# A change to a kernel

A Trainium2 kernel in raw Bass. Each change is traced through the code before it is run; then its result is given, and at the end why.

## The inputs

From the reference program:

~~~python
kernel_name = 'mk_adj_resnorm_d2_adj_r2_73db6b'
~~~

The reference program's inputs, by name, type and shape:

~~~text
x: float32 [8, 1024, 256]
adj: float32 [1024, 1024]
L0_gnn_Wq: float32 [256, 256]
L0_gnn_Wk: float32 [256, 256]
L0_gnn_Wv: float32 [256, 256]
L1_gnn_Wq: float32 [256, 256]
L1_gnn_bq: float32 [256]
L1_gnn_Wk: float32 [256, 256]
L1_gnn_bk: float32 [256]
L1_gnn_Wv: float32 [256, 256]
L1_gnn_bv: float32 [256]
L1_gnn_Wo: float32 [256, 256]
L1_gnn_bo: float32 [256]
~~~

## The kernel

This version passes the check below. Parts that the changes do not touch are left out, as marked.

~~~python
from contextlib import ExitStack
import numpy as np
import concourse.bass as bass
from concourse import mybir
ALU = mybir.AluOpType
ACT = mybir.ActivationFunctionType
F32 = mybir.dt.float32
F32R = mybir.dt.float32r
B, N, D, H = 8, 1024, 256, 8
HD = D // H
P = 128
C = D // P
T = N // P
HALF = 512
TH = HALF // P
HPG = P // HD
HG = H // HPG
GQ = 256
QT = GQ // P
UPG = QT * HPG
GROUPS = HG * (N // GQ)
UNITS = GROUPS * UPG
MASK = 1.0e9
EPS = 1e-5
QSCALE = -1.0 / float(np.sqrt(np.float32(HD)))
RING = 6
SUMS, COLS = 6, 7
WO_BANK = (COLS, COLS, 1, SUMS)
TURN_AT = 6
NRING = 3
ADJ = 4
def job_list():
    jobs = [(("xT", c, q), "dve") for q in range(2) for c in range(C)]
    jobs += [(("G", 0, m), "dve") for m in range(C)]
    jobs += [(("v0", p), "dve") for p in range(T // 2)]
    jobs += [(("rel", 0, m), "dve") for m in range(T)]
    jobs += [(("G", 1, m), "dve") for m in range(C)]
    jobs += [(("out", 0, t), "dve") for t in range(TH)]
    jobs += [(("rel", 1, m), "dve") for m in range(TURN_AT)]
    jobs += [(("x1T", 0, c), "dve") for c in range(C)]
    jobs += [(("rel", 1, m), "dve") for m in range(TURN_AT, T)]
    jobs += [(("qk", 0, w), "act") for w in range(2)]
    jobs += [(("out", 1, t), "dve") for t in range(TH)]
    jobs += [(("qk", 0, 2), "act"), (("v1", 0, 0), "dve")]
    jobs += [(("x1T", 1, c), "dve") for c in range(C)]
    jobs += [(("v1", 0, 1), "dve")]
    jobs += [(("qk", 1, w), "act") for w in range(2)]
    jobs += [(("v1", 1, p), "dve") for p in range(TH // 2)]
    jobs += [(("qk", h, w), "act") for h, w in ((1, 2), (0, 3), (1, 3))]
    return jobs
JOBS = job_list()
CUT = [name for name, _ in JOBS if name[0] in ("xT", "G", "v0", "rel", "x1T")]
QK_ORDER = [name[1:] for name, _ in JOBS if name[0] == "qk"]
INDEX = {name: i for i, (name, _) in enumerate(JOBS)}
DRAINS = {e: sum(1 for _, x in JOBS if x == e) for e in ("act", "dve")}
FIRST_BANK = (4 - (len(JOBS) - 2)) % RING
def bank(name):
    return (INDEX[name] + FIRST_BANK) % RING
def filled(name):
    return INDEX[name] + 1
def drained(name):
    i = INDEX[name]
    e = JOBS[i][1]
    return e, sum(1 for _, x in JOBS[:i + 1] if x == e)
def cut_high(name):
    return CUT.index(name) + 1
def act_copies_second(u):
    g, r = divmod(u, UPG)
    return r == 3 or (g >= 6 and r == 2)
def out_bank(g):
    return SUMS if g < GROUPS - 1 else 0
def unit(u):
    g, r = divmod(u, UPG)
    hg, qp = divmod(g, N // GQ)
    qi, j = divmod(r, HPG)
    return g, hg, qp * GQ, qi, j
def build(nc, x, adj, wq0, wk0, wv0, wq1, bq1, wk1, bk1, wv1, bv1, wo1, bo1, out):
    with ExitStack() as ctx:
        def sb(name, shape, dt=F32):
            return ctx.enter_context(nc.sbuf_tensor(name, shape, dt))
        def sem(name):
            return ctx.enter_context(nc.semaphore(name))
        PS = ctx.enter_context(nc.psum_tensor("PS", [P, 8, HALF], F32))
        def overlay(size, *sets):
            found = []
            for one in sets:
                with ExitStack() as place:
                    for name, shape, dt in one:
                        found.append(place.enter_context(nc.sbuf_tensor(name, shape, dt)))
            sb(sets[0][0][0] + "_place", [P, size])
            return found
# ... lines 92 to 100 left out
        ident = sb("ident", [P, P])
        ones = sb("ones", [P, HD])
        pick = sb("pick", [P, 1])
        mhalf = sb("mhalf", [P, T])
# ... lines 105 to 107 left out
        x1 = sb("x1", [P, T, D])
        qhi = QO = sb("QO", [P, HG, N])
        qlo = sb("qlo", [P, HG, N])
        k0 = sb("k0", [P, 2, N])
        QS = sb("QS", [P, 2, HPG, GQ])
        KS0 = sb("KS0", [P, HPG, N])
        vs, v0h = overlay(T * D, [("vs", [P, T, D], F32)], [("v0h", [P, T, D], F32R)])
        KS1, adjr, sq, rf = overlay(
            HPG * N,
            [("KS1", [P, HPG, N], F32)],
            [("adjr", [P, ADJ, HALF], F32),
             ("sq", [P, 2, HALF], F32),
             ("rf", [P, 2, HALF], F32)])
        pt, nr, rel, xT, v0l, k1, G, x1Ta, _, x1Tb = overlay(
            2 * HPG * T * GQ + NRING * N,
            [("pt", [P, 2, HPG, T, GQ], F32), ("nr", [P, NRING, N], F32)],
            [("rel", [P, 2, T, HALF], F32R),
             ("xT", [P, 2, C, N], F32R),
# ... lines 126 to 129 left out
            [("before_x1Tb", [P, 2 * T * HALF], F32), ("x1Tb", [P, 2, C, HALF], F32R)])
        stats = sb("stats", [P, T, 6])
        nsq = sb("nsq", [P, T])
        rnorm = sb("rnorm", [P, T])
        mv = sb("mv", [P, T, 2])
        rstd = sb("rstd", [P, T])
        shift = sb("shift", [P, T])
        least = sb("least", [P, UNITS])
        rowsum = sb("rowsum", [P, UNITS])
        rrow = sb("rrow", [P, UPG])
        v0 = (v0h, v0l)
        x1T = ((x1Ta[:], x1Tal[:]), (x1Tb[:, 0], x1Tb[:, 1]))
        sums = QO[:, HG - 1, HALF:N]
        rexp = k0[:, 0, 0:QT * P].rearrange("p (q j d) -> p q j d", q=QT, j=HPG)
        rT = k0[:, 1, 0:GQ]
        w0, w1in = [pt[:, 0, k, 0:6].rearrange("p (w c) d -> p w c d", c=C) for k in range(2)]
        passed = sem("passed")
        w0_in = sem("w0_in")
        w1_in = sem("w1_in")
        wo_in = sem("wo_in")
        mask_in = [sem(f"mask_in{k}") for k in range(2)]
        consts = sem("consts")
        setup_pe = sem("setup_pe")
        setup_high = sem("setup_high")
        setup_dve = sem("setup_dve")
        w1_high = sem("w1_high")
        w1_low = sem("w1_low")
        bias_ready = sem("bias_ready")
        mask_ready = sem("mask_ready")
        x_in = sem("x_in")
        adj_in = [sem(f"adj_in{k}") for k in range(ADJ)]
        bank_filled = sem("bank_filled")
        high = sem("high")
        act_drained = sem("act_drained")
        dve_drained = sem("dve_drained")
        rel_cut = sem("rel_cut")
# ... lines 166 to 170 left out
        rnorm_ready = sem("rnorm_ready")
        stat_step = sem("stat_step")
        var_ready = sem("var_ready")
        pool_step = sem("pool_step")
        rstd_ready = sem("rstd_ready")
        x1_ready = sem("x1_ready")
        x1b_ready = sem("x1b_ready")
        hi_ready = sem("hi_ready")
        lo_ready = sem("lo_ready")
        ks_in = [[sem(f"ks_in{g}{j}") for j in range(HPG)] for g in range(HG)]
        qs_in = [[sem(f"qs_in{g}{j}") for j in range(HPG)] for g in range(2)]
        scores = sem("scores")
        masked = sem("masked")
# ... lines 184 to 190 left out
        rT_filled = sem("rT_filled")
        rT_ready = sem("rT_ready")
        pv_done = sem("pv_done")
        o_ready = sem("o_ready")
        wo_filled = sem("wo_filled")
        wo_drained = sem("wo_drained")
        y_ready = sem("y_ready")
        out_done = sem("out_done")
        block = ctx.enter_context(nc.Block())
        xv = x.rearrange("b (t p) d -> b p t d", p=P)
        ov = out.rearrange("b (t p) d -> b p t d", p=P)
        adjv = adj.rearrange("(t p) n -> p t n", p=P)
        wview = lambda w: w.rearrange("(c p) e -> p c e", p=P)
        row = lambda v: v.rearrange("(a n) -> a n", a=1)
        K_LOADS = 16 * 2 * 4
        def alone(eng, signal, value):
            eng.wait_ge(signal, value)
            eng.sem_inc(passed, 1)
        def load_x(sp, b):
            sp.dma_start(xs[:], xv[bass.ds(b, 1)].rearrange("o p t d -> p (o t) d")).then_inc(x_in, 16)
        def load_adj(sp, i):
            h, m = divmod(i, T)
            sp.dma_start(adjr[:, i % ADJ], adjv[:, m, h * HALF:(h + 1) * HALF]).then_inc(adj_in[i % ADJ], 16)
        def load_k(sp, hg, cols, inc):
            for j in range(HPG):
                for r in range(4):
                    sp.dma_start((KS1 if hg else KS0)[r * HD:(r + 1) * HD, j, cols],
                                 (k1 if hg else k0)[j * HD:(j + 1) * HD, r % 2, cols]).then_inc(ks_in[hg][j], inc)
        def load_q(sp, g):
            _, hg, q0, _, _ = unit(g * UPG)
            for j in range(HPG):
                for r, src in enumerate((qhi, qhi, qlo, qlo)):
                    sp.dma_start(QS[r * HD:(r + 1) * HD, g % 2, j, :],
                                 src[j * HD:(j + 1) * HD, hg, q0:q0 + GQ]).then_inc(qs_in[g % 2][j], 16)
        def load_first_q(sp):
            for j in range(HPG):
                for r, src in enumerate((qhi, qhi, qlo, qlo)):
                    sp.dma_start(QS[r * HD:(r + 1) * HD, :, j, :],
                                 src[j * HD:(j + 1) * HD, 0, 0:2 * GQ].rearrange("p (g q) -> p g q", g=2)) \
                      .then_inc(qs_in[0][j], 16)
        @block.sync
        def _(sp):
            for w, src in enumerate((wq0, wk0, wv0)):
                sp.dma_start(w0[:, w], wview(src)).then_inc(w0_in, 16)
            for w, src in enumerate((wq1, wk1, wv1)):
                sp.dma_start(w1in[:, w], wview(src)).then_inc(w1_in, 16)
            for dst, src in ((bqc, bq1), (bkc, bk1)):
                for c in range(C):
                    sp.dma_start(dst[:, c:c + 1], src[c * P:(c + 1) * P].rearrange("(p a) -> p a", a=1)) \
                      .then_inc(w1_in, 16)
            load_x(sp, 0)
            for k in range(2):
                tiles = slice(k * TH, (k + 1) * TH)
                sp.dma_start(negmask[:, tiles], adjv[:, tiles]).then_inc(mask_in[k], 16)
            sp.dma_start(wo[:], wview(wo1)).then_inc(wo_in, 16)
            for dst, src in ((bvb, bv1), (bob, bo1)):
                sp.dma_start(dst[:], row(src).to_broadcast([P, D])).then_inc(wo_in, 16)
            for i in range(ADJ):
                load_adj(sp, i)
            with sp.Fori(0, B) as b:
                for i in range(ADJ, 2 * T):
                    h0, m0 = divmod(i - ADJ, T)
                    sp.wait_ge(dve_drained, 1 + b * DRAINS["dve"] + drained(("rel", h0, m0))[1])
                    load_adj(sp, i)
                first, second = slice(0, HALF), slice(HALF, N)
                sp.wait_ge(lo_ready, b * 4 * HG + 1)
                load_k(sp, 0, first, 16)
                sp.wait_ge(lo_ready, b * 4 * HG + 2)
                load_first_q(sp)
                sp.wait_ge(lo_ready, b * 4 * HG + QK_ORDER.index((1, 0)) + 1)
                load_k(sp, 0, second, 16)
                sp.wait_ge(lo_ready, (b + 1) * 4 * HG)
                load_k(sp, 1, slice(0, N), 32)
                sp.wait_ge(x1_ready, 1 + (b + 1) * T)
                load_x(sp, (b + 1) % B)
                for g in range(2, GROUPS):
                    sp.wait_ge(scores, 1 + b * UNITS + (g - 1) * UPG)
                    load_q(sp, g)
                sp.wait_ge(scores, 1 + (b + 1) * UNITS)
                for i in range(ADJ):
                    load_adj(sp, i)
                sp.wait_ge(y_ready, (b + 1) * T)
                sp.dma_start(ov[bass.ds(b, 1)].rearrange("o p t d -> p (o t) d"), x1[:]).then_inc(out_done, 16)
            sp.wait_ge(x_in, (B + 1) * 16)
            for k in range(ADJ):
                sp.wait_ge(adj_in[k], (B * (2 * T // ADJ) + 1) * 16)
            sp.wait_ge(out_done, 16 + B * 16)
        def inverse_deviation(pool, b, k, tiles, steps):
            pool.wait_ge(var_ready, b * 3 + k + 1)
            pool.tensor_tensor(rstd[:, tiles], mv[:, tiles, 1], eps[:, tiles], ALU.add).then_inc(pool_step, 1)
            pool.wait_ge(pool_step, steps + 1)
            return pool.tensor_tensor(rstd[:, tiles], rstd[:, tiles], mhalf[:, tiles], ALU.pow)
        @block.gpsimd
        def _(pool):
            pool.memset(ident[:], 0.0).then_inc(pool_step, 1)
            pool.memset(pick[:], 0.0).then_inc(pool_step, 1)
            for dst, value in ((ones, 1.0), (mhalf, -0.5), (eps, EPS), (minus, -1.0)):
                pool.memset(dst[:], value).then_inc(consts, 1)
            pool.wait_ge(pool_step, 2)
            pool.affine_select(out=ident[:], in_=ident[:], compare_op=ALU.not_equal, fill=1.0, base=0,
                               pattern=[[-1, P]], channel_multiplier=1).then_inc(consts, 1)
            for g in range(HPG):
                pool.affine_select(out=pick[:], in_=pick[:], compare_op=ALU.not_equal, fill=1.0,
                                   base=-g * HD, pattern=[[0, 1]], channel_multiplier=1).then_inc(pool_step, 1)
                pool.wait_ge(pool_step, 3 + g)
            pool.memset(rnorm[:], 0.0).then_inc(consts, 1)
            first = 2 + HPG
            per = 6
            with pool.Fori(0, B) as b:
                for h in range(2):
                    tiles = slice(h * TH, (h + 1) * TH)
                    pool.wait_ge(nsq_ready, b * 2 + h + 1)
                    pool.tensor_tensor(rnorm[:, tiles], nsq[:, tiles], mhalf[:, tiles], ALU.pow) \
                        .then_inc(rnorm_ready, 1)
                    inverse_deviation(pool, b, h, tiles, first + b * per + h).then_inc(rstd_ready, 1)
                    if h == 0:
                        alone(pool, rstd_ready, b * 2 + 1)
                        for t in range(2):
                            pool.tensor_scalar(x1[:, t], x1[:, t], mv[:, t, 0:1], rstd[:, t:t + 1],
                                               ALU.subtract, ALU.mult).then_inc(x1_ready, 1)
                pool.wait_ge(wo_in, 16 * 3)
                for h in range(2):
                    for t in range(h * TH, (h + 1) * TH):
                        if t == h * TH:
                            pool.wait_ge(bank_filled, b * len(JOBS) + filled(("x1T", h, C - 1)))
                        pool.tensor_tensor(x1[:, t], x1[:, t], bob[:], ALU.add).then_inc(x1b_ready, 1)
                for g in range(GROUPS):
                    pool.wait_ge(probs, b * UNITS + (g + 1) * UPG)
                    pool.tensor_tensor(rrow[:], rowsum[:, g * UPG:(g + 1) * UPG], minus[:], ALU.pow) \
                        .then_inc(rrow_ready, 1)
                    alone(pool, rT_filled, 1 + b * GROUPS + g)
                    alone(pool, rrow_ready, b * GROUPS + g + 1)
                    pool.tensor_copy(rexp, rrow[:].rearrange("p (q j a) -> p q j a", q=QT, a=1)
                                     .to_broadcast([P, QT, HPG, HD])).then_inc(rexp_ready, 1)
                steps = first + b * per + 2
                inverse_deviation(pool, b, 2, slice(0, T), steps).then_inc(pool_step, 1)
                pool.wait_ge(pool_step, steps + 2)
                pool.tensor_tensor(shift[:], mv[:, :, 0], rstd[:], ALU.mult).then_inc(pool_step, 1)
                pool.wait_ge(pool_step, steps + 3)
                pool.tensor_tensor(shift[:], shift[:], minus[:], ALU.mult).then_inc(pool_step, 1)
                alone(pool, pool_step, steps + 4)
                for t in range(T):
                    pool.tensor_scalar(x1[:, t], x1[:, t], rstd[:, t:t + 1], shift[:, t:t + 1],
                                       ALU.mult, ALU.add).then_inc(y_ready, 1)
        @block.tensor
        def _(pe):
            mm = nc.tensor.matmul
            for s in (pv_done, scores, rT_filled):
                pe.sem_inc(s, 1)
            def wait_drained(b, name):
                e, n = drained(name)
                pe.wait_ge(act_drained if e == "act" else dve_drained, 1 + b * DRAINS[e] + n)
            def start_job(b, name):
                i = INDEX[name]
                if i >= RING:
                    wait_drained(b, JOBS[i - RING][0])
                return PS[:, bank(name)]
            def three_passes(to, stationary, moving, first, final):
                for n, (r, k) in enumerate(((0, 0), (0, 1), (1, 0))):
                    last = mm(to, stationary(r), moving(k), start=first and n == 0, stop=final and n == 2)
                return last
            pe.wait_ge(consts, 6)
# ... lines 353 to 360 left out
            with pe.Fori(0, B) as b:
# ... lines 362 to 369 left out
                def project_g(h):
                    cols = slice(h * HALF, (h + 1) * HALF)
                    to = [start_job(b, ("G", h, m)) for m in range(C)]
                    for k in range(2):
                        if h == 0 and k == 1:
                            wait_drained(b, ("xT", C - 1, 0))
                        for m in range(C):
                            for c in range(C):
                                for r in range(2 - k):
                                    last = mm(to[m], A0[:, r, c, m * P:(m + 1) * P], xT[:, k, c, cols],
                                              start=(k == c == r == 0), stop=(k == 1 and c == C - 1))
                            if k == 1:
                                last.then_inc(bank_filled, 1)
# ... lines 383 to 395 left out
                def add_squares(h, m):
                    pe.wait_ge(squared, b * 2 * T + h * T + m + 1)
                    g = m % 4
                    mm(PS[g * HD:(g + 1) * HD, SUMS], ones[:], sq[:, m % 2],
                       start=(m < 4), stop=(m >= 4)).then_inc(sums_added, 1)
                def rel_tiles(h, tiles):
                    if tiles[0] == 0:
                        wait_drained(b, ("G", h, C - 1))
                    for m in tiles:
                        to = start_job(b, ("rel", h, m))
                        for c in range(C):
                            last = three_passes(to, lambda r: xT[:, r, c, m * P:(m + 1) * P],
                                                lambda k: G[:, k, c, :], c == 0, c == C - 1)
                        last.then_inc(bank_filled, 1)
                        if m >= 2:
                            add_squares(h, m - 2)
                def norm_columns(h):
                    pe.wait_ge(sums_out, b * 2 + h + 1)
                    for t in range(TH):
                        last = mm(PS[:, COLS, t:t + 1], sums[:, t * P:(t + 1) * P], pick[:],
                                  start=True, stop=True)
                    last.then_inc(cols_ready, 1)
                def out_tiles(h):
                    pe.wait_ge(rel_cut, b * 2 * T + (h + 1) * T)
                    for t in range(TH):
                        to = start_job(b, ("out", h, t))
                        for m in range(T):
                            last = three_passes(to[:, 0:D], lambda r: rel[:, r, m, t * P:(t + 1) * P],
                                                lambda k: v0[k][:, m, :], m == 0, m == T - 1)
                        last.then_inc(bank_filled, 1)
                        if t == 0:
                            norm_columns(h)
                def turn_x1(h):
                    pe.wait_ge(x1_ready, 1 + b * T + (h + 1) * TH)
                    for c in range(C):
                        to = start_job(b, ("x1T", h, c))
                        for i in range(TH):
                            last = nc.tensor.transpose(to[:, i * P:(i + 1) * P],
                                                       x1[:, h * TH + i, c * P:(c + 1) * P], ident[:])
                        last.then_inc(bank_filled, 1)
                def project_qk(h, parts):
                    for w in parts:
                        hg, q = divmod(w, 2)
                        to = start_job(b, ("qk", h, w))
                        for k in range(2):
                            if w == 0:
                                if k:
                                    wait_drained(b, ("x1T", h, C - 1))
                                else:
                                    pe.wait_ge(high, b * len(CUT) + cut_high(("x1T", h, C - 1)))
                            for c in range(C):
                                for r in range(2 - k):
                                    last = mm(to, w1[:, 0 if q else 1, r, c, hg * P:(hg + 1) * P],
                                              x1T[h][k][:, c, :], start=(k == c == r == 0),
                                              stop=(k == 1 and c == C - 1))
                        last.then_inc(bank_filled, 1)
                def values(h, pairs):
                    for p in pairs:
                        to = start_job(b, ("v1", h, p))
                        for i in range(2):
                            t = 2 * p + i
                            for c in range(C):
                                last = three_passes(to[:, i * D:(i + 1) * D],
                                                    lambda r: x1T[h][r][:, c, t * P:(t + 1) * P],
                                                    lambda k: w1[:, 2, k, c, :], c == 0, c == C - 1)
                        last.then_inc(bank_filled, 1)
# ... lines 462 to 475 left out
                out_tiles(1)
                project_qk(0, (2,))
                values(0, (0,))
                turn_x1(1)
                values(0, (1,))
                project_qk(1, (0, 1))
                values(1, (0, 1))
                project_qk(1, (2,))
                project_qk(0, (3,))
                def score(u):
                    g, hg, q0, qi, j = unit(u)
                    if u >= 2:
                        pe.wait_ge(masked, b * UNITS + u - 1)
                    if qi == 0 and g % 2 == 0:
                        pe.wait_ge(qs_in[0][j], (b * (GROUPS // 2) + g // 2 + 1) * 16 * 4)
                    if qi == 0 and g % 2 == 1 and g > 1:
                        pe.wait_ge(qs_in[1][j], (b * (GROUPS // 2 - 1) + g // 2) * 16 * 4)
                    if qi == 0 and q0 == 0:
                        pe.wait_ge(ks_in[hg][j], (b + 1) * K_LOADS)
                    for h in range(2):
                        last = mm(PS[:, 2 * (u % 2) + h], QS[:, g % 2, j, qi * P:(qi + 1) * P].bitcast(F32R),
                                  (KS1 if hg else KS0)[:, j, h * HALF:(h + 1) * HALF].bitcast(F32R),
                                  start=True, stop=True)
                    last.then_inc(scores, 1)
                def turn(u):
                    pe.wait_ge(probs, b * UNITS + u + 1)
                    for k, (free, done) in enumerate(((pt_a, turned_a), (pt_b, turned_b))):
                        pe.wait_ge(free, 1 + b * UNITS + u)
                        for i in range(TH):
                            t = k * TH + i
                            last = nc.tensor.transpose(PS[:, 4 + k, i * P:(i + 1) * P],
                                                       nr[:, u % NRING, t * P:(t + 1) * P], ident[:])
                        last.then_inc(done, 1)
                def outputs(g, t):
                    hg = unit(g * UPG)[1]
                    if t == 0:
                        pe.wait_ge(pt_a, 1 + b * UNITS + (g + 1) * UPG)
                        pe.wait_ge(pt_b, 1 + b * UNITS + (g + 1) * UPG)
                        if g < GROUPS - 1:
                            pe.wait_ge(o_ready, 1 + b * GROUPS + g)
                    for j in range(HPG):
                        h = hg * HPG + j
                        last = mm(PS[j * HD:(j + 1) * HD, out_bank(g), 0:GQ], vs[:, t, h * HD:(h + 1) * HD],
                                  pt[:, g % 2, j, t, :], start=(t == 0), stop=(t == T - 1))
                    if t == T - 1:
                        last.then_inc(pv_done, 1)
                def turn_rowsums(g):
                    pe.wait_ge(rexp_ready, b * GROUPS + g + 1)
                    pe.wait_ge(rT_ready, 1 + b * GROUPS + g)
                    for qi in range(QT):
                        last = nc.tensor.transpose(PS[:, COLS, qi * P:(qi + 1) * P],
                                                   rexp[:, qi].rearrange("p j d -> p (j d)"), ident[:])
                    last.then_inc(rT_filled, 1)
                def project_out(p):
                    if p == 0:
                        pe.wait_ge(wo_in, 16 * 3)
                    pe.wait_ge(o_ready, 1 + b * GROUPS + GROUPS // 2 + p + 1)
                    for i in range(2):
                        t = 2 * p + i
                        for c in range(C):
                            last = mm(PS[:, WO_BANK[p], i * D:(i + 1) * D], QO[:, c, t * P:(t + 1) * P],
                                      wo[:, c, :], start=(c == 0), stop=(c == C - 1))
                    last.then_inc(wo_filled, 1)
                wait_drained(b, ("qk", 1, 1))
                wait_drained(b, ("v1", 1, 0))
                score(0)
                wait_drained(b, ("v1", 1, 1))
                wait_drained(b, ("qk", 1, 2))
                score(1)
                project_qk(1, (3,))
                wait_drained(b, ("qk", 1, 3))
                for u in range(UNITS):
                    g, r = divmod(u, UPG)
                    if u + 2 < UNITS:
                        score(u + 2)
                    if g >= 6 and r == 1:
                        project_out(g - 6)
                    turn(u)
# ... lines 554 to 559 left out
                for t in range(T):
                    if t == TH:
                        pe.wait_ge(wo_drained, 1 + b * (T // 2) + 2)
                        turn_rowsums(GROUPS - 1)
                    outputs(GROUPS - 1, t)
                project_out(2)
                project_out(3)
        @block.scalar
        def _(act):
# ... lines 569 to 577 left out
            with act.Fori(0, B) as b:
                def fill_wait(name):
                    act.wait_ge(bank_filled, b * len(JOBS) + filled(name))
                    return PS[:, bank(name)]
                def high_half(dst, name):
                    act.activation(dst, fill_wait(name), ACT.Copy).then_inc(high, 1)
# ... lines 584 to 588 left out
                for p in range(T // 2):
                    high_half(v0h[:, 2 * p:2 * p + 2, :].rearrange("p t d -> p (t d)"), ("v0", p))
                def rel_high(h, tiles):
                    for m in tiles:
                        i = h * T + m
                        act.wait_ge(dve_drained, 1 + b * DRAINS["dve"] + drained(("rel", h, m))[1])
                        act.activation(rel[:, 0, m, :], rf[:, i % 2], ACT.Copy).then_inc(high, 1)
                        if i >= 2:
                            act.wait_ge(sums_added, b * 2 * T + i - 1)
                        act.activation(sq[:, i % 2], rf[:, i % 2], ACT.Square).then_inc(squared, 1)
                def move_sums(h):
                    act.wait_ge(sums_added, b * 2 * T + (h + 1) * T)
                    if h:
                        act.wait_ge(cols_ready, b * 2 + h)
                    act.activation(sums, PS[:, SUMS], ACT.Copy).then_inc(sums_out, 1)
                def high_x1T(h):
                    for c in range(C):
                        high_half(x1T[h][0][:, c, :], ("x1T", h, c))
                def drain_qk(h, parts):
                    for w in parts:
                        hg, q = divmod(w, 2)
                        n = QK_ORDER.index((h, w))
                        if n == 0:
# ... lines 612 to 614 left out
                        act.activation(rf[:, n % 2], fill_wait(("qk", h, w)), ACT.Identity,
                                       bias=(bqc if q else bkc)[:, hg:hg + 1],
                                       scale=QSCALE if q else 1.0).then_inc(act_drained, 1)
                        act.wait_ge(act_drained, 1 + b * DRAINS["act"] + drained(("qk", h, w))[1])
                        dst = qhi[:, hg] if q else (k1 if hg else k0)[:, 0]
                        act.activation(dst[:, h * HALF:(h + 1) * HALF].bitcast(F32R), rf[:, n % 2],
                                       ACT.Copy).then_inc(hi_ready, 1)
# ... lines 622 to 635 left out
                def exps(u):
                    act.wait_ge(masked, b * UNITS + u + 1)
                    act.activation(nr[:, u % NRING], nr[:, u % NRING], ACT.Exp, bias=least[:, u:u + 1],
                                   scale=-1.0, accum_out=rowsum[:, u:u + 1]).then_inc(probs, 1)
                def rowsums_out(g):
                    act.wait_ge(rT_filled, 1 + b * GROUPS + g + 1)
                    act.wait_ge(o_ready, 1 + b * GROUPS + g)
                    act.activation(rT, PS[:, COLS, 0:GQ], ACT.Copy).then_inc(rT_ready, 1)
                exps(0)
                drain_qk(1, (3,))
                exps(1)
                for u in range(UNITS):
                    g, r = divmod(u, UPG)
                    _, _, _, qi, j = unit(u)
                    if u == UPG + HPG - 1:
                        for head in range(HPG):
                            act.wait_ge(ks_in[1][head], (b + 1) * K_LOADS)
                    if r == 0 and g >= 2:
                        act.wait_ge(pv_done, 1 + b * GROUPS + g - 1)
                    act.wait_ge(turned_a, b * UNITS + u + 1)
                    act.activation(pt[:, g % 2, j, 0:TH, qi * P:(qi + 1) * P],
                                   PS[:, 4].rearrange("p (t q) -> p t q", q=P), ACT.Copy).then_inc(pt_a, 1)
                    if act_copies_second(u):
                        act.wait_ge(turned_b, b * UNITS + u + 1)
                        act.activation(pt[:, g % 2, j, TH:T, qi * P:(qi + 1) * P],
                                       PS[:, 5].rearrange("p (t q) -> p t q", q=P), ACT.Copy).then_inc(pt_b, 1)
                    if u + 2 < UNITS:
                        exps(u + 2)
                    if g >= 1 and r == 6:
                        rowsums_out(g - 1)
                rowsums_out(GROUPS - 1)
        @block.vector
        def _(dve):
            v = nc.vector
            for s in (dve_drained, pt_b, o_ready, x1_ready, wo_drained):
                dve.sem_inc(s, 1)
            dve.sem_inc(out_done, 16)
            dve.wait_ge(setup_high, 2 * C)
            for m in range(C):
                v.tensor_tensor(A0[:, 1, m, :], PS[:, m, 0:D], A0[:, 0, m, :].bitcast(F32),
                                ALU.subtract).then_inc(setup_dve, 1)
                v.tensor_tensor(wv0T[:, 1, m, :], PS[:, 2 + m, 0:D], wv0T[:, 0, m, :].bitcast(F32),
                                ALU.subtract).then_inc(setup_dve, 1)
            dve.wait_ge(w1_high, 3)
            for w in range(3):
                v.tensor_tensor(w1[:, w, 1], w1in[:, w], w1[:, w, 0].bitcast(F32), ALU.subtract) \
                    .then_inc(w1_low, 1)
            v.tensor_scalar(bqc[:], bqc[:], QSCALE, None, ALU.mult).then_inc(bias_ready, 1)
            for k in range(2):
                dve.wait_ge(mask_in[k], 16)
                tiles = slice(k * TH, (k + 1) * TH)
                v.tensor_scalar(negmask[:, tiles], negmask[:, tiles], 1.0, -MASK, ALU.subtract, ALU.mult) \
                    .then_inc(mask_ready, 1)
            dve.wait_ge(mask_ready, 2)
            with dve.Fori(0, B) as b:
                def fill_wait(name):
                    dve.wait_ge(bank_filled, b * len(JOBS) + filled(name))
                    return PS[:, bank(name)]
                def low_half(dst, hi, name):
                    dve.wait_ge(high, b * len(CUT) + cut_high(name))
                    v.tensor_tensor(dst, PS[:, bank(name)], hi.bitcast(F32), ALU.subtract) \
                        .then_inc(dve_drained, 1)
                for q in range(2):
                    for c in range(C):
                        cols = slice(q * HALF, (q + 1) * HALF)
                        low_half(xT[:, 1, c, cols], xT[:, 0, c, cols], ("xT", c, q))
                for m in range(C):
# ... lines 703 to 706 left out
                def low_x1T(h):
                    for c in range(C):
                        low_half(x1T[h][1][:, c, :], x1T[h][0][:, c, :], ("x1T", h, c))
                def mask_rel(h):
                    def cut_rel(m):
                        i = h * T + m
                        dve.wait_ge(high, b * len(CUT) + cut_high(("rel", h, m)))
                        v.tensor_tensor(rel[:, 1, m, :], rf[:, i % 2], rel[:, 0, m, :].bitcast(F32),
                                        ALU.subtract).then_inc(rel_cut, 1)
                    for m in range(T):
# ... lines 717 to 721 left out
                        v.tensor_tensor(rf[:, i % 2], fill_wait(("rel", h, m)), adjr[:, i % ADJ], ALU.mult) \
                            .then_inc(dve_drained, 1)
                        if m >= 1 and not (h == 1 and m == TURN_AT):
                            cut_rel(m - 1)
                        if h == 1 and m in (2, 3):
                            normalise([m])
                        if h == 1 and m == TURN_AT - 1:
                            cut_rel(m)
                            low_x1T(0)
                    cut_rel(T - 1)
                def norm_out(h):
                    dve.wait_ge(cols_ready, b * 2 + h + 1)
                    v.tensor_copy(nsq[:, h * TH:(h + 1) * TH], PS[:, COLS, 0:TH]).then_inc(nsq_ready, 1)
                def residual(h):
                    dve.wait_ge(rnorm_ready, b * 2 + h + 1)
                    if h == 0:
                        dve.wait_ge(out_done, 16 + b * 16)
                    for i in range(TH):
                        t = h * TH + i
                        v.scalar_tensor_tensor(out=x1[:, t], in0=fill_wait(("out", h, i))[:, 0:D],
                                               scalar=rnorm[:, t:t + 1], in1=xs[:, t], op0=ALU.mult,
                                               op1=ALU.add).then_inc(dve_drained, 1)
                        dve.wait_ge(dve_drained, 1 + b * DRAINS["dve"] + drained(("out", h, i))[1])
                        v.bn_stats(stats[:, t], x1[:, t]).then_inc(stat_step, 1)
                    alone(dve, stat_step, b * 2 * T + (h + 1) * TH)
                    for i in range(TH):
                        t = h * TH + i
                        last = v.bn_aggr(mv[:, t], stats[:, t])
                    last.then_inc(var_ready, 1)
                def normalise(tiles):
                    dve.wait_ge(rstd_ready, b * 2 + tiles[0] // TH + 1)
                    for t in tiles:
                        v.tensor_scalar(x1[:, t], x1[:, t], mv[:, t, 0:1], rstd[:, t:t + 1],
                                        ALU.subtract, ALU.mult).then_inc(x1_ready, 1)
                def cut(h, parts):
                    for w in parts:
                        hg, q = divmod(w, 2)
                        n = QK_ORDER.index((h, w))
                        cols = slice(h * HALF, (h + 1) * HALF)
                        kh = (k1 if hg else k0)
                        hi, lo = (qhi[:, hg], qlo[:, hg]) if q else (kh[:, 0], kh[:, 1])
                        dve.wait_ge(hi_ready, b * 4 * HG + n + 1)
                        v.tensor_tensor(lo[:, cols].bitcast(F32R), rf[:, n % 2], hi[:, cols], ALU.subtract) \
                            .then_inc(lo_ready, 1)
                def add_bv(h, pairs):
                    if h == 0 and pairs[0] == 0:
                        dve.wait_ge(wo_in, 16 * 3)
                    for p in pairs:
                        t = h * TH + 2 * p
                        src = fill_wait(("v1", h, p)).rearrange("p (t d) -> p t d", d=D)
                        v.tensor_tensor(vs[:, t:t + 2, :], src, bvb[:].rearrange("p (a d) -> p a d", a=1)
                                        .to_broadcast([P, 2, D]), ALU.add).then_inc(dve_drained, 1)
                mask_rel(0)
                for m in range(C):
                    low_half(G[:, 1, m, :], G[:, 0, m, :], ("G", 1, m))
                norm_out(0)
                residual(0)
                mask_rel(1)
                cut(0, (0, 1))
                norm_out(1)
                residual(1)
                normalise(range(TH, T))
                cut(0, (2,))
                add_bv(0, (0,))
                low_x1T(1)
                add_bv(0, (1,))
                cut(1, (0, 1))
                add_bv(1, (0, 1))
                def mask_scores(u):
                    _, _, q0, qi, _ = unit(u)
                    if u >= NRING:
                        dve.wait_ge(turned_b, b * UNITS + u - NRING + 1)
                    alone(dve, scores, 1 + b * UNITS + u + 1)
                    k = 2 * (u % 2)
                    v.tensor_tensor_reduce(out=nr[:, u % NRING], in0=PS[:, k:k + 2].rearrange("p k n -> p (k n)"),
                                           in1=negmask[:, q0 // P + qi], scale=1.0, scalar=3.0e38,
                                           op0=ALU.add, op1=ALU.min,
                                           accum_out=least[:, u:u + 1]).then_inc(masked, 1)
                def group_out(g):
                    _, hg, q0, _, _ = unit(g * UPG)
                    dve.wait_ge(pv_done, 1 + b * GROUPS + g + 1)
                    dve.wait_ge(rT_ready, 1 + b * GROUPS + g + 1)
                    v.tensor_tensor(QO[:, hg, q0:q0 + GQ], PS[:, out_bank(g), 0:GQ], rT, ALU.mult) \
                        .then_inc(o_ready, 1)
                def residual_out(p):
                    if p == 0:
                        dve.wait_ge(x1b_ready, (b + 1) * T)
                    dve.wait_ge(wo_filled, b * (T // 2) + p + 1)
                    dst = x1[:, 2 * p:2 * p + 2, :].rearrange("p t d -> p (t d)")
                    v.tensor_tensor(dst, PS[:, WO_BANK[p]], dst, ALU.add).then_inc(wo_drained, 1)
                def residual_stats(p, i):
                    dve.wait_ge(wo_drained, 1 + b * (T // 2) + p + 1)
                    v.bn_stats(stats[:, 2 * p + i], x1[:, 2 * p + i]).then_inc(stat_step, 1)
                mask_scores(0)
                cut(1, (2,))
                cut(0, (3,))
                mask_scores(1)
                cut(1, (3,))
                for u in range(UNITS):
                    g, r = divmod(u, UPG)
                    _, _, _, qi, j = unit(u)
                    if r == 0 and g >= 2:
                        group_out(g - 2)
                    if u + 2 < UNITS:
                        mask_scores(u + 2)
                    if u == 2 * UPG - 1:
                        for head in range(HPG):
                            dve.wait_ge(ks_in[1][head], (b + 1) * K_LOADS)
                    if not act_copies_second(u):
                        dve.wait_ge(turned_b, b * UNITS + u + 1)
                        v.tensor_copy(pt[:, g % 2, j, TH:T, qi * P:(qi + 1) * P],
                                      PS[:, 5].rearrange("p (t q) -> p t q", q=P)).then_inc(pt_b, 1)
                    if g >= 6 and r == 2:
                        residual_out(g - 6)
                    if g >= 6 and r in (4, 5):
                        residual_stats(g - 6, r - 4)
                group_out(GROUPS - 2)
                group_out(GROUPS - 1)
                for p in (2, 3):
                    residual_out(p)
                    for i in range(2):
                        residual_stats(p, i)
                    alone(dve, stat_step, b * 2 * T + T + 2 * p + 2)
                    for t in range(T - 2) if p == 2 else (T - 2, T - 1):
                        last = v.bn_aggr(mv[:, t], stats[:, t])
                last.then_inc(var_ready, 1)
_INS = ["x", "adj", "L0_gnn_Wq", "L0_gnn_Wk", "L0_gnn_Wv", "L1_gnn_Wq", "L1_gnn_bq", "L1_gnn_Wk", "L1_gnn_bk",
        "L1_gnn_Wv", "L1_gnn_bv", "L1_gnn_Wo", "L1_gnn_bo"]
def kernel(**inputs):
# ... lines 851 to 854 left out
    for name in _INS:
        a = np.ascontiguousarray(inputs[name])
        arrays[f"in_{name}"] = a
        args.append(nc.dram_tensor(f"in_{name}", a.shape, mybir.dt.from_np(a.dtype), kind="ExternalInput").ap())
    out = nc.dram_tensor("out_0", (B, N, D), F32, kind="ExternalOutput").ap()
# ... lines 860 to 863 left out
~~~

## The check

Each version is built for the chip and then run in the instruction-level simulator with its race detector on. The run must end, and the outputs must be finite and agree with the reference within bounds. A version can fail by a data race, a semaphore race, a deadlock, NaN or inf, wrong values, a read of memory that it has not written, or a refusal by the build. The simulator fills memory that was never written with NaN and refuses most reads of bytes that still belong to an earlier tile. The race detector takes semaphore waits and drains, with what follows from them, as order. Queue order serves between TensorE's matmuls and transposes, except in the row-tile case below; on another engine it does not order a compute instruction's write after an earlier compute instruction's read, whatever the distance. It also counts as data races, when nothing orders them, two engines on one PSUM bank and 32-partition quadrant, reads included; two matmuls from different row tiles of one tiling mode into one bank and quadrant; and two Pool instructions in which different Q7 cores both read or both write the same 16 partitions, the cores being counted from each operand's start partition. A wait on an engine's compute instruction covers its earlier compute instructions. Most reads of SBUF or PSUM bytes last written under another tensor's name are refused, padding included.

## Change 1, to the kernel above

~~~diff
--- before.py
+++ after.py
@@ -27,6 +27,7 @@
 SUMS, COLS = 6, 7
 WO_BANK = (COLS, COLS, 1, SUMS)
 TURN_AT = 6
+PARTS = 3
 NRING = 3
 ADJ = 4
 def job_list():
@@ -148,6 +149,7 @@
         w1_in = sem("w1_in")
         wo_in = sem("wo_in")
         mask_in = [sem(f"mask_in{k}") for k in range(2)]
+        stacks_ready = sem("stacks_ready")
         consts = sem("consts")
         setup_pe = sem("setup_pe")
         setup_high = sem("setup_high")
@@ -202,7 +204,8 @@
         adjv = adj.rearrange("(t p) n -> p t n", p=P)
         wview = lambda w: w.rearrange("(c p) e -> p c e", p=P)
         row = lambda v: v.rearrange("(a n) -> a n", a=1)
-        K_LOADS = 16 * 2 * 4
+        K_LOADS = 16 * 2 * PARTS
+        Q_LOADS = 16 * PARTS
         def alone(eng, signal, value):
             eng.wait_ge(signal, value)
             eng.sem_inc(passed, 1)
@@ -213,18 +216,18 @@
             sp.dma_start(adjr[:, i % ADJ], adjv[:, m, h * HALF:(h + 1) * HALF]).then_inc(adj_in[i % ADJ], 16)
         def load_k(sp, hg, cols, inc):
             for j in range(HPG):
-                for r in range(4):
+                for r in range(PARTS):
                     sp.dma_start((KS1 if hg else KS0)[r * HD:(r + 1) * HD, j, cols],
                                  (k1 if hg else k0)[j * HD:(j + 1) * HD, r % 2, cols]).then_inc(ks_in[hg][j], inc)
         def load_q(sp, g):
             _, hg, q0, _, _ = unit(g * UPG)
             for j in range(HPG):
-                for r, src in enumerate((qhi, qhi, qlo, qlo)):
+                for r, src in enumerate((qhi, qhi, qlo)):
                     sp.dma_start(QS[r * HD:(r + 1) * HD, g % 2, j, :],
                                  src[j * HD:(j + 1) * HD, hg, q0:q0 + GQ]).then_inc(qs_in[g % 2][j], 16)
         def load_first_q(sp):
             for j in range(HPG):
-                for r, src in enumerate((qhi, qhi, qlo, qlo)):
+                for r, src in enumerate((qhi, qhi, qlo)):
                     sp.dma_start(QS[r * HD:(r + 1) * HD, :, j, :],
                                  src[j * HD:(j + 1) * HD, 0, 0:2 * GQ].rearrange("p (g q) -> p g q", g=2)) \
                       .then_inc(qs_in[0][j], 16)
@@ -276,7 +279,7 @@
                 sp.wait_ge(adj_in[k], (B * (2 * T // ADJ) + 1) * 16)
             sp.wait_ge(out_done, 16 + B * 16)
         def inverse_deviation(pool, b, k, tiles, steps):
-            pool.wait_ge(var_ready, b * 3 + k + 1)
+            pool.wait_ge(var_ready, b * 4 + k + 1)
             pool.tensor_tensor(rstd[:, tiles], mv[:, tiles, 1], eps[:, tiles], ALU.add).then_inc(pool_step, 1)
             pool.wait_ge(pool_step, steps + 1)
             return pool.tensor_tensor(rstd[:, tiles], rstd[:, tiles], mhalf[:, tiles], ALU.pow)
@@ -284,6 +287,8 @@
         def _(pool):
             pool.memset(ident[:], 0.0).then_inc(pool_step, 1)
             pool.memset(pick[:], 0.0).then_inc(pool_step, 1)
+            pool.memset(QS[PARTS * HD:P], 0.0).then_inc(stacks_ready, 1)
+            pool.memset(KS0[PARTS * HD:P], 0.0).then_inc(stacks_ready, 1)
             for dst, value in ((ones, 1.0), (mhalf, -0.5), (eps, EPS), (minus, -1.0)):
                 pool.memset(dst[:], value).then_inc(consts, 1)
             pool.wait_ge(pool_step, 2)
@@ -295,16 +300,17 @@
                 pool.wait_ge(pool_step, 3 + g)
             pool.memset(rnorm[:], 0.0).then_inc(consts, 1)
             first = 2 + HPG
-            per = 6
+            per = 7
             with pool.Fori(0, B) as b:
                 for h in range(2):
                     tiles = slice(h * TH, (h + 1) * TH)
                     pool.wait_ge(nsq_ready, b * 2 + h + 1)
                     pool.tensor_tensor(rnorm[:, tiles], nsq[:, tiles], mhalf[:, tiles], ALU.pow) \
                         .then_inc(rnorm_ready, 1)
-                    inverse_deviation(pool, b, h, tiles, first + b * per + h).then_inc(rstd_ready, 1)
+                    for k, part in enumerate((tiles,) if h == 0 else (slice(TH, T - 1), slice(T - 1, T))):
+                        inverse_deviation(pool, b, h + k, part, first + b * per + h + k).then_inc(rstd_ready, 1)
                     if h == 0:
-                        alone(pool, rstd_ready, b * 2 + 1)
+                        alone(pool, rstd_ready, b * 3 + 1)
                         for t in range(2):
                             pool.tensor_scalar(x1[:, t], x1[:, t], mv[:, t, 0:1], rstd[:, t:t + 1],
                                                ALU.subtract, ALU.mult).then_inc(x1_ready, 1)
@@ -322,8 +328,8 @@
                     alone(pool, rrow_ready, b * GROUPS + g + 1)
                     pool.tensor_copy(rexp, rrow[:].rearrange("p (q j a) -> p q j a", q=QT, a=1)
                                      .to_broadcast([P, QT, HPG, HD])).then_inc(rexp_ready, 1)
-                steps = first + b * per + 2
-                inverse_deviation(pool, b, 2, slice(0, T), steps).then_inc(pool_step, 1)
+                steps = first + b * per + 3
+                inverse_deviation(pool, b, 3, slice(0, T), steps).then_inc(pool_step, 1)
                 pool.wait_ge(pool_step, steps + 2)
                 pool.tensor_tensor(shift[:], mv[:, :, 0], rstd[:], ALU.mult).then_inc(pool_step, 1)
                 pool.wait_ge(pool_step, steps + 3)
@@ -487,9 +493,9 @@
                     if u >= 2:
                         pe.wait_ge(masked, b * UNITS + u - 1)
                     if qi == 0 and g % 2 == 0:
-                        pe.wait_ge(qs_in[0][j], (b * (GROUPS // 2) + g // 2 + 1) * 16 * 4)
+                        pe.wait_ge(qs_in[0][j], (b * (GROUPS // 2) + g // 2 + 1) * Q_LOADS)
                     if qi == 0 and g % 2 == 1 and g > 1:
-                        pe.wait_ge(qs_in[1][j], (b * (GROUPS // 2 - 1) + g // 2) * 16 * 4)
+                        pe.wait_ge(qs_in[1][j], (b * (GROUPS // 2 - 1) + g // 2) * Q_LOADS)
                     if qi == 0 and q0 == 0:
                         pe.wait_ge(ks_in[hg][j], (b + 1) * K_LOADS)
                     for h in range(2):
@@ -536,6 +542,7 @@
                             last = mm(PS[:, WO_BANK[p], i * D:(i + 1) * D], QO[:, c, t * P:(t + 1) * P],
                                       wo[:, c, :], start=(c == 0), stop=(c == C - 1))
                     last.then_inc(wo_filled, 1)
+                pe.wait_ge(stacks_ready, 2)
                 wait_drained(b, ("qk", 1, 1))
                 wait_drained(b, ("v1", 1, 0))
                 score(0)
@@ -743,13 +750,15 @@
                                                op1=ALU.add).then_inc(dve_drained, 1)
                         dve.wait_ge(dve_drained, 1 + b * DRAINS["dve"] + drained(("out", h, i))[1])
                         v.bn_stats(stats[:, t], x1[:, t]).then_inc(stat_step, 1)
-                    alone(dve, stat_step, b * 2 * T + (h + 1) * TH)
-                    for i in range(TH):
-                        t = h * TH + i
-                        last = v.bn_aggr(mv[:, t], stats[:, t])
-                    last.then_inc(var_ready, 1)
+                        if i == TH - 1 or (h == 1 and i == TH - 2):
+                            alone(dve, stat_step, b * 2 * T + t + 1)
+                            for n in range(h * TH, t + 1) if h == 0 or i < TH - 1 else (t,):
+                                last = v.bn_aggr(mv[:, n], stats[:, n])
+                            last.then_inc(var_ready, 1)
+                        if h == 1 and i == TH - 2:
+                            normalise(range(TH, T - 1))
                 def normalise(tiles):
-                    dve.wait_ge(rstd_ready, b * 2 + tiles[0] // TH + 1)
+                    dve.wait_ge(rstd_ready, b * 3 + (0, 1, 2)[(tiles[0] >= TH) + (tiles[0] == T - 1)] + 1)
                     for t in tiles:
                         v.tensor_scalar(x1[:, t], x1[:, t], mv[:, t, 0:1], rstd[:, t:t + 1],
                                         ALU.subtract, ALU.mult).then_inc(x1_ready, 1)
@@ -780,7 +789,7 @@
                 cut(0, (0, 1))
                 norm_out(1)
                 residual(1)
-                normalise(range(TH, T))
+                normalise([T - 1])
                 cut(0, (2,))
                 add_bv(0, (0,))
                 low_x1T(1)
~~~

### Trace

1. The hunks in order.
- `PARTS = 3`, new semaphore `stacks_ready`.
- `K_LOADS = 16*2*3 = 96`, `Q_LOADS = 48`.
- `load_k`, `load_q`, `load_first_q` write only partitions 0..95 of `KS0`, `KS1`, `QS`. The stacks are (hi, lo, hi) for k and (hi, hi, lo) for q.
- `var_ready` stride 3 to 4.
- Two Pool memsets: `QS[96:128]`, `KS0[96:128]`, each incrementing `stacks_ready`.
- Pool: `per = 7`; the h=1 `inverse_deviation` splits into `slice(4, 7)` and `slice(7, 8)`; `rstd_ready` stride 2 to 3; final call k=3.
- PE: `qs_in` waits use `Q_LOADS`; `pe.wait_ge(stacks_ready, 2)` before `score(0)`.
- DVE: `residual` runs `bn_aggr` inside the loop; `normalise(range(TH, T - 1))` at h=1, i=2; `normalise([T - 1])` afterwards.

2. Load counts. `ks_in[0][j]` gets 3×16 from the first half and 3×16 from the second, 96. `ks_in[1][j]` gets 3×32 = 96. Both equal `K_LOADS` per batch. `qs_in[0][j]` gets 48 from `load_first_q` and 48 each at g=2, 4, 6; the waits are (4b+1..4b+4)×48. `qs_in[1][j]` gets 48 at g=3, 5, 7 against (3b+1..3b+3)×48. Every wait is a full count.

3. The memsets. `QS` and `KS0` are plain `sb` tensors, and Pool may write SBUF; 32 partitions from 96. The loads write partitions 0..95, disjoint from them. PE reads partitions 96..127 only after `pe.wait_ge(stacks_ready, 2)`, which needs both. Do the Pool neighbours conflict under the Q7 rule? Counted from the start partition, these memsets put cores 0 and 1 on partitions 96..127, whereas `memset(ident[:])`, `memset(pick[:])` and `memset(ones)` put cores 6 and 7 there, with no wait between. The tensors differ. If the rule goes by partitions rather than bytes, this is a race at setup; the wording of the check leaves that open, so it stays a possibility.

4. `var_ready` per batch: h=0 at i=3 (4b+1), h=1 at i=2 (4b+2), h=1 at i=3 (4b+3), the tail (4b+4). Pool waits `b * 4 + k + 1` with k = 0, 1, 2, 3. They match. The `bn_aggr` ranges are 0..3, 4..6, (7,), behind `alone(dve, stat_step, 16b + t + 1)` = 4, 7, 8.

5. `pool_step`: `first = 6`. Adds at 7b+7 (k=0, wait steps+1 = 7b+7), 7b+8 (k=1), 7b+9 (k=2). Tail: steps = 7b+9; add gives 7b+10, pow 7b+11, the two `shift` ops 7b+12 and 7b+13. Batch b+1 starts from 7(b+1)+6 = 7b+13. Seven increments, `per = 7`.

6. `rstd_ready`: 3b+1, 3b+2, 3b+3. `normalise([2])` and `[3]` give index 0, wait 3b+1; `range(4, 7)` gives index 1, wait 3b+2; `[7]` gives 1+1 = 2, wait 3b+3. Can DVE block inside `residual(1)`? At i=2 it increments `var_ready` to 4b+2, then waits `rstd_ready` 3b+2. Pool has passed `nsq_ready` 2b+2 (from `norm_out(1)`, earlier) and waits only for that `var_ready`. PE's `out_tiles(1)` does not wait on `x1_ready`. No cycle. `x1_ready` still gains 2+2+3+1 = 8, and `turn_x1(1)` waits for all of them. `x1[:, 4:7]` is rewritten after its `bn_stats` reads completed (`alone` at 7). Pool's later work on `rstd[:, 7]` and `mv[:, 7]` touches other columns than DVE's reads.

7. `KS1`. `score(u)` still reads all 128 partitions: `(KS1 if hg else KS0)[:, j, h * HALF:(h + 1) * HALF].bitcast(F32R)`. In the passing code `for r in range(4)` wrote `KS1[96:128]`. Now r runs 0..2, partitions 0..95. The memsets name `QS` and `KS0` only. No printed line writes `KS1[96:128]`.

8. What do those bytes hold? `KS1, adjr, sq, rf = overlay(HPG * N, ...)`: `KS1` is 4096 floats per partition; `adjr` is 4×512 = 2048, `sq` 1024, `rf` 1024, total 4096 from the same start. So `KS1[:, 0:2]` lies on `adjr`, `KS1[:, 2]` on `sq`, `KS1[:, 3]` on `rf`. All three are written on 128 partitions earlier in each batch: `load_adj` writes `adjr[:, i % ADJ]`, ACT writes `sq[:, i % 2]` and `rf[:, n % 2]`.

9. First trip that reads it: `unit(32)` gives g=4, hg=1, q0=0, qi=0, j=0. `score(32)` is issued at u=30 of batch 0, after `ks_in[1][0] >= 96`. Its moving operand is `KS1[:, 0, 0:512]`, the bytes of `adjr[:, 0]`. Partitions 0..95 were rewritten as `KS1`; partitions 96..127 were last written by `load_adj(sp, 12)` under the name `adjr`. The check refuses most reads of bytes last written under another tensor's name. The zero rows of `QS[96:128]` would cancel finite values in the product, but the read takes place regardless. Units 33, 34, 35 repeat it on `adjr[:, 2]`, `sq` and `rf`.

10. Is that read also unordered against those last writers? `load_k(sp, 1, ...)` follows `sp.wait_ge(lo_ready, 8(b+1))`; DVE's last `cut` waited on `hi_ready` 8, which follows ACT's last `rf` and `sq` writes, and DVE's `adjr` reads come earlier in its queue. The `adj_in` wait would lie in the left-out lines of `mask_rel`. PE waits on `ks_in[1][j]`, so the chain reaches the matmul. The next `load_adj` follows `sp.wait_ge(scores, 1 + (b + 1) * UNITS)`. The access is ordered; its fault is the name on the bytes.

11. Values: the dropped product is qlo·klo, second order in the rounding residue, small beside the three kept. Units 0..31 use `KS0`, zero against zero in rows 96..127. The score matmul still spans 128 rows, so no row tiling appears. Parts of `drain_qk`, `kernel` and `mask_rel` are left out; the diff has no hunk in those lines.

12. Weighing. Steps 2 and 4 to 6 close all new counts. Step 3 leaves a possible Pool race at setup, dependent on how the core rule is read. Step 9 is certain on every schedule: `score(32)` in batch 0 reads `KS1[96:128, 0]`, last written as `adjr`. The forecast is a refused read of memory holding another tensor's data.

Verdict before the run: it reads memory that it has not written, or goes out of bounds (chance of passing: 6 in 100).

### Result

The version failed with a data race.

~~~text
RaceCondition: Serialization hazard (Pool instruction with Q7 core 6 writing SBUF partitions 96-111 then Pool instruction with Q7 core 0 writing SBUF partitions 96-111): the earlier instruction is Pool instruction #6 and engine Pool is only synchronized with Pool instructions through #4 when the current instruction issues; two Q7 cores both reading, or both writing, the same 16 SBUF partitions at the same time can corrupt data and hang the Pool engine (seen on trn2 hardware). Make the Pool engine wait for the earlier instruction's completion before it issues the current one.
Earlier instruction:
I-325 :  PL Memset out=[dt.float32@pick_set:[[1, 128], [1, 1]]] mode=Const constant=0  update:S[pool_step]++1
Current instruction:
I-326 :  PL Memset out=[dt.float32@QS_set+196608:[[2048, 32], [1, 2048]]] mode=Const constant=0  update:S[stacks_ready]++1
~~~

## Trying a fix

Step 3 found it: `memset(pick[:])`, Pool #6, puts core 6 on partitions 96-111; `memset(QS[PARTS * HD:P])` puts core 0 there, while Pool is synchronized only through #4. Reading only the loaded 96 rows removes both padding memsets and the `KS1` fault of steps 7 to 9.

~~~diff
--- before.py
+++ after.py
@@ -150,5 +150,4 @@
         wo_in = sem("wo_in")
         mask_in = [sem(f"mask_in{k}") for k in range(2)]
-        stacks_ready = sem("stacks_ready")
         consts = sem("consts")
         setup_pe = sem("setup_pe")
@@ -288,6 +287,4 @@
             pool.memset(ident[:], 0.0).then_inc(pool_step, 1)
             pool.memset(pick[:], 0.0).then_inc(pool_step, 1)
-            pool.memset(QS[PARTS * HD:P], 0.0).then_inc(stacks_ready, 1)
-            pool.memset(KS0[PARTS * HD:P], 0.0).then_inc(stacks_ready, 1)
             for dst, value in ((ones, 1.0), (mhalf, -0.5), (eps, EPS), (minus, -1.0)):
                 pool.memset(dst[:], value).then_inc(consts, 1)
@@ -500,6 +497,7 @@
                         pe.wait_ge(ks_in[hg][j], (b + 1) * K_LOADS)
                     for h in range(2):
-                        last = mm(PS[:, 2 * (u % 2) + h], QS[:, g % 2, j, qi * P:(qi + 1) * P].bitcast(F32R),
-                                  (KS1 if hg else KS0)[:, j, h * HALF:(h + 1) * HALF].bitcast(F32R),
+                        last = mm(PS[:, 2 * (u % 2) + h],
+                                  QS[0:PARTS * HD, g % 2, j, qi * P:(qi + 1) * P].bitcast(F32R),
+                                  (KS1 if hg else KS0)[0:PARTS * HD, j, h * HALF:(h + 1) * HALF].bitcast(F32R),
                                   start=True, stop=True)
                     last.then_inc(scores, 1)
@@ -543,5 +541,4 @@
                                       wo[:, c, :], start=(c == 0), stop=(c == C - 1))
                     last.then_inc(wo_filled, 1)
-                pe.wait_ge(stacks_ready, 2)
                 wait_drained(b, ("qk", 1, 1))
                 wait_drained(b, ("v1", 1, 0))
~~~

No Pool instruction now starts at partition 96, and no score reads the unfilled rows of `QS`, `KS0` or `KS1`. The three products and all load counts stay. The new risk is a 96-row contraction: it starts at row 0 and should span the full row tile, so queue order should serve. Rounding from the dropped low product and the new split of `rstd` have not yet met the run. A pass is likely. Chance of passing: 84 in 100.

The patched version passed the check.

The run confirms that the version passes in the simulator with neither padding memset and with 96-row score operands; the patched version was not run on a chip. The patch cures the fault: the conflicting writes are gone, and so is the read of `KS1[96:128]`. It gives up the change's zero padding with `stacks_ready`, and keeps the three-part stacks and the new counts. The refusal of that read stays unproven.

## Why change 1 failed

The deciding rule comes from the check's description and the message: two unordered Pool instructions in which different Q7 cores both read or both write the same 16 partitions are a race, cores counted from the operand's start partition, whatever the tensor. In the passing kernel the `ident` and `pick` memsets are also unordered, but both start at partition 0, so each partition keeps its core.

The Trainium skill, GPSIMD Engine Reference, agrees that consecutive Pool instructions are no barrier between cores. The message reports corruption and hangs on trn2.

The trace in hindsight. Step 3 named the right instructions and cores, then let them go: "If the rule goes by partitions rather than bytes, this is a race at setup; the wording of the check leaves that open". It does not. The check speaks of different cores that both write "the same 16 partitions" and sets no condition on bytes or tensors. The step assumed that "The tensors differ" might excuse the pair.

Step 12 therefore misranked it as "a possible Pool race at setup". It is certain, and it lies in the Pool setup, long before `score(32)` at u=30 of batch 0.

The counts in steps 2 and 4 to 6 recount correctly. The `KS1[96:128]` read of steps 7 to 9 follows from the code, but no run showed its refusal: the race stopped the failing version first, and the patched version no longer makes the read.

To carry over. When a change adds a Pool instruction whose operand starts at another partition than its Pool neighbours' operands, count the Q7 cores from each start partition. Where different cores both read or both write the same 16 partitions, look for a wait on the earlier instruction's completion before the later one issues; different tensors do not excuse the pair under this check. Rank such a setup fault ahead of one met inside the loop.
